# A change to a kernel

A Trainium2 kernel in raw Bass. Each change is traced through the code before it is run; then its result is given, and at the end why.

## The inputs

The reference program's inputs, by name, type and shape:

~~~text
x: float32 [32, 64, 256]
ctx_2048: float32 [32, 64, 256]
L0_ffn_router_weight: float32 [256, 64]
L0_ffn_gate_proj: float32 [64, 256, 96]
L0_ffn_up_proj: float32 [64, 256, 96]
L0_ffn_down_proj: float32 [64, 96, 256]
~~~

## The kernel

This version passes the check below. Parts that the changes do not touch are left out, as marked.

~~~python
from contextlib import ExitStack
import numpy as np
import concourse.bass as bass
from concourse import mybir
P = 128
BATCH, SEQ, D = 32, 64, 256
TOKENS = BATCH * SEQ
TILES = TOKENS // P
HALVES = P // SEQ
DC = D // P
EXPERTS, INNER, TOPK = 64, 96, 8
CAP = 2 * (512 * TOPK) // EXPERTS
ROW = D + EXPERTS
RING = 4
HOT = 12
PARTS = 3
XRING = 24
YRING = 8
LEAD = XRING - HOT
LEAST = 7
CLOSER = 10
TURN = 3
SUMS = 2
GROUP = 2
EARLY = GROUP * TILES
SLOTS = EARLY
LATE = 2
LATES = (EXPERTS - EARLY) // LATE
LATE_STEP = 3
FETCH = 8
SPIN_FIRST = 20
SPIN_COLS = 384
SPIN_RANK = (6, 2)
SPIN_INDEX = (0, 4, 0, 28)
EPS = 1e-5
KEY = TOKENS
MARK = -3.0e38
CHOSEN_KEY = 1 << 18
# ... lines 39 to 43 left out
ALU = mybir.AluOpType
ACT = mybir.ActivationFunctionType
AX = mybir.AxisListType
def build(nc, tok, wgu, wd, wr, out):
    table = nc.dram_tensor("table", [TOKENS + P, ROW], F32, kind="Internal").ap()
    sums = [nc.dram_tensor(f"sum{n}", [TOKENS + P, D], F32, kind="Internal").ap() for n in range(SUMS)]
    out_rows = out.rearrange("b s d -> (b s) d")
    with ExitStack() as ctx:
        def sb(name, shape, dt=F32):
            return ctx.enter_context(nc.sbuf_tensor(name, shape, dt))
        def sem(name):
            return ctx.enter_context(nc.semaphore(name))
        wgu_sb = sb("wgu_sb", [P, SLOTS, DC * 2 * INNER])
        wd_sb = sb("wd_sb", [INNER, SLOTS, D])
        wr_sb = sb("wr_sb", [P, DC, EXPERTS])
        tok_sb = sb("tok_sb", [P, TILES, 3 * D])
        xn = sb("xn", [P, 2, D])
        probs = sb("probs", [P, 2, HALVES * DC * D])
        vT = sb("vT", [P, 2, HALVES * DC * SEQ])
        mean_of = sb("mean_of", [P, P])
        zeros = sb("zeros", [P, ROW])
        xe = sb("xe", [P, XRING, ROW])
        xeT = sb("xeT", [P, 2, D])
        token_hot = sb("token_hot", [P, 2, HOT, P], BF16)
        token_of = sb("token_of", [P, HOT])
        within = sb("within", [P, P], F16)
        tile_no = sb("tile_no", [P, TILES])
        sg = sb("sg", [P, 2, INNER])
        h = sb("h", [P, 2, INNER])
        hT = sb("hT", [INNER, 2, P])
        row = sb("row", [P, RING, ROW])
        xnT = sb("xnT", [P, 2, D])
        slot_hot = sb("slot_hot", [P, 2, CAP, TOPK], F16)
        expert_hot = sb("expert_hot", [P, EXPERTS, TOPK], F16)
        expert_tok = sb("expert_tok", [P, 2, EXPERTS, TOPK], F16)
        ident = sb("ident", [P, P])
        before = sb("before", [P, P], BF16)
# ... lines 81 to 98 left out
        empty = sb("empty", [P, EXPERTS])[:, :]
        p_top = sb("p_top", [P, TILES, TOPK])
        p_toprec = sb("p_toprec", [P, TILES])
        e_top = sb("e_top", [P, TILES, TOPK])
        e_sum = sb("e_sum", [P, TILES])
        p_marked = sb("p_marked", [P, 2, EXPERTS])
        chosen = sb("chosen", [P, 2, EXPERTS], BF16)
        earlier = sb("earlier", [P, RING, EXPERTS], F16)
        dest = sb("dest", [P, 2, TOPK], I32)
        dest_parts = sb("dest_parts", [P, 2, 2, TOPK], I32)
        dest_half = sb("dest_half", [P, 2, 2, TOPK], F16)
        shift1 = sb("shift1", [P, 2])
        shift2 = sb("shift2", [P, 2])
        index = sb("index", [P, EXPERTS], U32)
        x1 = tok_sb[:, :, 0:D]
        ye = probs[:, :, :].rearrange("p a (n d) -> p (a n) d", d=D)
        ye_parts = tok_sb[:, 0:HOT, D:D + PARTS * D // 2].bitcast(BF16).rearrange("p e (k d) -> p e k d", d=D)
        pattern_of = [slot_no[:, :, :].rearrange("p a b -> p (a b)"), expert_no[:, :, :].rearrange("p a b -> p (a b)"),
                      earlier[:, 0, :], token_no[:, :], spare[:, :], tile_no[:, :]]
        first = SLOTS - 3 * len(pattern_of)
        patterns = [wgu_sb[:, first + 3 * n:first + 3 * n + 3, :].rearrange("p e f -> p (e f)")[:, 0:to.shape[1]].bitcast(I32)
                    for n, to in enumerate(pattern_of)]
        flat_w = wgu_sb[:, :, :].rearrange("p e f -> p (e f)")
        span = TOKENS // P * D
        last = [flat_w[:, n * span:(n + 1) * span].rearrange("p (t d) -> p t d", d=D) for n in range(SUMS)]
        ps = ctx.enter_context(nc.psum_tensor("ps", [P, 8, 512], F32))
        def scores_ps(t2):
            return ps[:, 2 * t2:2 * t2 + 2, :]
        mix_ps = ps[:, 4, 0:D]
        index_ps = ps[:, 5, 0:EXPERTS]
        spin_ps = ps[:, 5, 512 - SPIN_COLS:512]
        def xnT_ps(t2):
            return ps[:, 6 + t2, 0:D]
        def logits_ps(t2):
            return ps[:, 6 + t2, D:D + EXPERTS]
        rank_ps = ps[:, 4, D:D + EXPERTS]
        def xeT_ps(e2):
            return ps[:, e2, 0:D]
        def gu_ps(e2):
            return ps[:, 2 + e2, 0:2 * INNER]
        hT_ps = ps[0:INNER, 4, 0:P]
        def ye_ps(e):
            return ps[:, 5 + (e % 2 if e < HOT else 0), 0:D]
        rest_ps = ps[:, 7, 0:D]
        def comb_ps(t2):
            return ps[:, 6 + t2, 0:D]
        def token_in(t2):
            return ps[:, 6 + t2, D:D + TILES * HOT].rearrange("p (t e) -> p t e", e=HOT)
        tok_loaded = [sem(f"tok_loaded{t}") for t in range(TILES)]
        wr_loaded = sem("wr_loaded")
        weights_loaded = sem("weights_loaded")
# ... lines 150 to 174 left out
        slot_hot_ready, expert_hot_ready, expert_tok_ready, index_summed = map(sem, (
            "slot_hot_ready", "expert_hot_ready", "expert_tok_ready", "index_summed"))
        empty_ready, index_ready = map(sem, ("empty_ready", "index_ready"))
        gathered = [sem(f"gathered{r}") for r in range(XRING)]
        scattered = [sem(f"scattered{n}") for n in range(SUMS)]
        xeT_ready, xeT_copied, gu_ready, sg_ready, h_ready = map(sem, (
            "xeT_ready", "xeT_copied", "gu_ready", "sg_ready", "h_ready"))
        hT_ready, hT_copied, ye_ready, ye_copied = map(sem, ("hT_ready", "hT_copied", "ye_ready", "ye_copied"))
        high_ready, rest_ready, mid_ready, parts_ready = map(sem, (
            "high_ready", "rest_ready", "mid_ready", "parts_ready"))
        within_ready, token_of_ready, token_in_ready, token_hot_ready, comb_ready, comb_added = map(sem, (
            "within_ready", "token_of_ready", "token_in_ready", "token_hot_ready", "comb_ready", "comb_added"))
        LAST = 8
        last_loaded = [[sem(f"last_loaded{n}_{c}") for c in range(LAST)] for n in range(SUMS)]
        last_half = sem("last_half")
        last_added = sem("last_added")
        out_stored = sem("out_stored")
        block = ctx.enter_context(nc.Block())
        def run(step):
            for s in range(EXPERTS + 3):
                step(s, lambda lag: 0 <= s - lag < EXPERTS)
        def steps(step, before={}):
            for s in range(-3, TILES + 2):
                if s in before:
                    before[s]()
                step(s, lambda lag: 0 <= s - lag < TILES)
        def reused(eng, semaphore, i, ring, per=1):
            if i >= ring:
                eng.wait_ge(semaphore, per * (i - ring + 1))
        def dma_reused(eng, semaphores, i, ring):
            if i >= ring:
                eng.wait_ge(semaphores[i % ring], 16 * (i // ring))
        @block.sync
        def _(sp):
            table_of = table[0:TOKENS, :].rearrange("(p t) d -> t p d", p=P)
            def load(t):
                sp.dma_start(tok_sb[:, t, :], tok[t * P:(t + 1) * P, :]).then_inc(tok_loaded[t], 16)
            def clear(n):
                sp.dma_start(sums[n].rearrange("(a p) d -> p a d", p=P),
                             zeros[:, 0:D].unsqueeze(1).broadcast_to([P, TOKENS // P + 1, D])
                             ).then_inc(zeros_stored, 16)
            def publish(t):
                sp.wait_ge(shares_ready, t + 1)
                sp.wait_ge(row_ready, t + 1)
                sp.dma_start(table_of[t], row[:, t % RING, :]).then_inc(row_stored[t % RING], 16)
            def weights(e, count, loaded):
                w = e % SLOTS
                sp.dma_start(wgu_sb[:, w:w + count, :], wgu[:, e:e + count, :]).then_inc(loaded, 16)
                sp.dma_start(wd_sb[:, w:w + count, :], wd[:, e:e + count, :]).then_inc(loaded, 16)
            for t in range(4):
                load(t)
            sp.dma_start(wr_sb[:, :, :], wr).then_inc(wr_loaded, 16)
            for t in range(4, FETCH):
                load(t)
            sp.wait_ge(zeros_set, 1)
            sp.dma_start(table[TOKENS:TOKENS + P, :], zeros[:, :]).then_inc(zeros_stored, 16)
            clear(0)
            for t in range(TILES):
                if t + FETCH < TILES:
                    load(t + FETCH)
                weights(t * GROUP, GROUP, weights_loaded)
                if t == FETCH:
                    clear(1)
                if t >= 1:
                    publish(t - 1)
            publish(TILES - 1)
            for j in range(LATES):
                sp.wait_ge(ye_ready, LATE_STEP * j + LATE)
                weights(EARLY + j * LATE, LATE, late_loaded[j])
            sp_last = [a[0:TOKENS, :].rearrange("(p t) d -> p t d", p=P) for a in sums]
            out_view = out_rows.rearrange("(t p) d -> p t d", p=P)
            w = TILES // LAST
            for n in range(SUMS):
                sp.wait_ge(scattered[n], 16 * SCATTERS)
                for c in range(LAST):
                    sp.dma_start(last[n][:, c * w:(c + 1) * w, :], sp_last[n][:, c * w:(c + 1) * w, :]
                                 ).then_inc(last_loaded[n][c], 16)
            for c in range(LAST):
                sp.wait_ge(last_added, (c + 1) * w)
                sp.dma_start(out_view[:, c * w:(c + 1) * w, :], x1[:, c * w:(c + 1) * w, :]).then_inc(out_stored, 16)
            sp.wait_ge(out_stored, 16 * LAST)
        @block.gpsimd
        def _(pool):
            def rstd(t, a, mv_ready, mv, ve_ready, ve, rstd_ready, out_, shift_ready, shift, times):
                pool.wait_ge(mv_ready, t + 1)
                pool.tensor_scalar(ve[:, a:a + 1], mv[:, a, 1:2], EPS, times, ALU.add, ALU.mult).then_inc(ve_ready, 1)
                pool.wait_ge(ve_ready, t + 1)
                pool.tensor_tensor(out_, ve[:, a:a + 1], neg_half[:, :], ALU.pow).then_inc(rstd_ready, 1)
                pool.wait_ge(rstd_ready, t + 1)
                pool.tensor_scalar(shift[:, a:a + 1], mv[:, a, 0:1], out_, -1.0, ALU.mult, ALU.mult
                                   ).then_inc(shift_ready, 1)
            def rstd1_of(t):
                rstd(t, t % 2, mv1_ready, mv1, ve1_ready, ve1, rstd1_ready, rstd1[:, t % 2:t % 2 + 1], shift1_ready, shift1,
                     SCALE ** -2)
            def rstd2_of(t):
                rstd(t, t % 2, mv2_ready, mv2, ve2_ready, ve2, rstd2_ready, rstd2[:, t:t + 1], shift2_ready, shift2, 1.0)
# ... lines 271 to 295 left out
            def step(s, ok):
                if ok(0):
                    t, a = s, s % 2
                    pool.wait_ge(srec_ready, t + 1)
                    reused(pool, mix_ready, t, 2)
                    pool.tensor_tensor(vT[:, a, :].rearrange("p (n s) -> p n s", s=SEQ),
                                       tok_sb[:, t, 2 * D:3 * D].rearrange("p (n s) -> p n s", s=SEQ),
                                       srec[:, a, :].unsqueeze(2).broadcast_to([P, HALVES * DC, SEQ]), ALU.mult
                                       ).then_inc(vT_ready, 1)
                if ok(2):
                    t, a, r = s - 2, (s - 2) % 2, (s - 2) % RING
                    pool.wait_ge(chosen_ready, t + 1)
                    if t >= 1:
                        pool.wait_ge(earlier_ready, t)
                    reused(pool, rank_ready, t, RING - 1)
                    pool.tensor_tensor(earlier[:, (r + 1) % RING, :], earlier[:, r, :], chosen[:, a, :], ALU.add
                                       ).then_inc(earlier_ready, 1)
                if ok(-3) and s >= -1:
                    rstd1_of(s + 3)
                if ok(0):
                    rstd2_of(s)
            steps(step, {2: lambda: pool.wait_ge(const_ready, CONSTS)})
            def gather(e):
                r = e % XRING
                if e >= XRING:
                    pool.wait_ge(h_ready, e - XRING + 1)
                pool.indirect_dma_start(xe[:, r, :], None, table,
                                        bass.IndirectOffsetOnAxis(ap=index[:, e:e + 1], axis=0)
                                        ).then_inc(gathered[r], 16)
            def scatter(e):
                n, k = e % SUMS, e - HOT
                pool.wait_ge(ye_copied, k + 1)
                if k >= SUMS:
                    pool.wait_ge(scattered[n], 16 * (k // SUMS))
                pool.indirect_dma_start(sums[n], bass.IndirectOffsetOnAxis(ap=index[:, e:e + 1], axis=0),
                                        ye[:, k % YRING, :], None, compute_op=ALU.add
                                        ).then_inc(scattered[n], 16)
            pool.wait_ge(index_ready, 1)
            pool.wait_ge(zeros_stored, 16 * ZEROS)
            for r in range(RING):
                pool.wait_ge(row_stored[r], 16 * (TILES // RING))
            ahead = HOT + LEAD
            for e in range(ahead):
                gather(e)
            for e in range(HOT, EXPERTS):
                if ahead < EXPERTS and not (e % CLOSER == CLOSER - 1 and ahead - e > LEAST):
                    gather(ahead)
                    ahead += 1
                scatter(e)
            for n in range(SUMS):
                pool.wait_ge(scattered[n], 16 * SCATTERS)
        @block.vector
        def _(dve):
            dve.memset(zeros[:, :], 0.0).then_inc(zeros_set, 1)
            def step(s, ok):
                if ok(0):
                    t, a = s, s % 2
                    dve.wait_ge(probs_ready, HALVES * DC * (t + 1))
                    reused(dve, vT_ready, t, 2)
                    dve.reciprocal(srec[:, a, :], ssum[:, a, :]).then_inc(srec_ready, 1)
                if ok(-1):
# ... lines 357 to 361 left out
                if ok(1):
                    t = s - 1
                    dve.wait_ge(logits_ready, t + 1)
                    dve.max(p_top[:, t, :], logits_ps(t % 2)).then_inc(top_ready, 1)
                if ok(-3):
                    t, a = s + 3, (s + 3) % 2
                    dve.wait_ge(tok_loaded[t], 16)
                    reused(dve, xn_ready, t, 2)
                    dve.bn_stats(stats1[:, a, :], tok_sb[:, t, 0:D]).then_inc(stats1_ready, 1)
                if ok(1):
                    t, a = s - 1, (s - 1) % 2
# ... lines 373 to 378 left out
                if ok(1):
# ... lines 380 to 382 left out
                    reused(dve, earlier_ready, t, 2)
                    dve.tensor_scalar(chosen[:, a, :], p_marked[:, a, :], MARK, None, ALU.is_le).then_inc(chosen_ready, 1)
                    dve.wait_ge(rstd2_ready, t + 1)
                    reused(dve, shares_ready, t, 2)
                    dve.tensor_scalar(lbias[:, a:a + 1], p_top[:, t, 0:1], rstd2[:, t:t + 1], -1.0,
                                      ALU.mult, ALU.mult).then_inc(lbias_ready, 1)
                if ok(1):
                    t, a = s - 1, (s - 1) % 2
                    dve.wait_ge(rank_ready, t + 1)
                    dve.max(dest[:, a, :], rank_ps).then_inc(dest_ready, 1)
                if ok(0):
                    t = s
                    dve.wait_ge(mix_ready, t + 1)
                    dve.wait_ge(xn_ready, t + 1)
                    dve.tensor_tensor(x1[:, t, :], mix_ps, x1[:, t, :], ALU.add).then_inc(x1_ready, 1)
                if ok(0):
                    t, a = s, s % 2
                    dve.wait_ge(x1_ready, t + 1)
                    dve.bn_stats(stats2[:, a, :], x1[:, t, :]).then_inc(stats2_ready, 1)
                if ok(1):
                    t, a = s - 1, (s - 1) % 2
# ... lines 404 to 427 left out
            def constants():
                for n, to in enumerate(pattern_of):
                    dve.wait_ge(pattern_ready, n + 1)
                    dve.tensor_copy(to, patterns[n]).then_inc(const_ready, 1)
                dve.wait_ge(wr_mean_ready, 1)
                dve.tensor_tensor(wr_sb[:, :, :], wr_sb[:, :, :],
                                  logits_ps(1).unsqueeze(1).broadcast_to([P, DC, EXPERTS]), ALU.subtract
                                  ).then_inc(wr_centred, 1)
            steps(step, {0: constants, 1: lambda: dve.wait_ge(const_ready, CONSTS)})
            dve.tensor_scalar(within[:, :], slot_no[:, :, 0], float(TILES), None, ALU.mult).then_inc(within_ready, 1)
            dve.wait_ge(index_summed, TILES)
            dve.tensor_scalar(empty, index_ps, 0.0, spare[:, 0:1], ALU.is_equal, ALU.mult).then_inc(empty_ready, 1)
            dve.wait_ge(empty_ready, 1)
            dve.scalar_tensor_tensor(index[:, :], index_ps, -1.0, empty, ALU.add, ALU.add
                                     ).then_inc(index_ready, 1)
            dve.tensor_tensor(e_top[:, :, :], p_top[:, :, :], p_top[:, :, 0:1].broadcast_to([P, TILES, TOPK]), ALU.subtract
                              ).then_inc(below_ready, 1)
            dve.scalar_tensor_tensor(token_of[:, :], index_ps[:, 0:HOT], -1.0, empty[:, 0:HOT], ALU.add, ALU.add
                                     ).then_inc(token_of_ready, 1)
            dve.wait_ge(below_ready, 1)
            dve.tensor_tensor(e_top[:, :, :], e_top[:, :, :], rstd2[:, :].unsqueeze(2).broadcast_to([P, TILES, TOPK]), ALU.mult
                              ).then_inc(scaled_ready, 1)
            dve.wait_ge(token_of_ready, 1)
            for t2 in range(2):
                dve.tensor_tensor(token_in(t2), token_of[:, :].unsqueeze(1).broadcast_to([P, TILES, HOT]),
                                  tile_no[:, :].unsqueeze(2).broadcast_to([P, TILES, HOT]), ALU.subtract
                                  ).then_inc(token_in_ready, 1)
            dve.wait_ge(e_top_ready, 1)
            dve.reduce_sum(e_sum[:, :], e_top[:, :, :], axis=AX.X).then_inc(e_sum_ready, 1)
            dve.wait_ge(e_sum_ready, 1)
            dve.reciprocal(p_toprec[:, :], e_sum[:, :]).then_inc(toprec_ready, 1)
            dve.wait_ge(toprec_ready, 1)
            def step_e(s, ok):
                if s >= COMB and (s - COMB) % TURN == 0 and 1 <= (s - COMB) // TURN <= TILES:
                    t = (s - COMB) // TURN - 1
                    dve.wait_ge(comb_ready, t + 1)
                    dve.scalar_tensor_tensor(x1[:, t, :], comb_ps(t % 2), p_toprec[:, t:t + 1], x1[:, t, :], ALU.mult, ALU.add
                                             ).then_inc(comb_added, 1)
                if ok(4) and s - 4 < HOT:
                    e = s - 4
                    dve.wait_ge(mid_ready, e + 1)
                    dve.tensor_tensor(ye_parts[:, e, 2, :], rest_ps, ye_parts[:, e, 1, :], ALU.subtract
                                      ).then_inc(parts_ready, 1)
                if ok(2):
                    e, a = s - 2, (s - 2) % 2
                    dve.wait_ge(hT_ready, e + 1)
                    reused(dve, ye_ready, e, 2)
                    dve.tensor_copy(hT[:, a, :], hT_ps).then_inc(hT_copied, 1)
                if ok(3) and s - 3 < HOT:
                    e = s - 3
                    dve.wait_ge(high_ready, e + 1)
                    reused(dve, parts_ready, e, 1)
                    dve.tensor_tensor(rest_ps, ye_ps(e), ye_parts[:, e, 0, :], ALU.subtract).then_inc(rest_ready, 1)
                if s >= COMB - 2 and (s - COMB + 2) % TURN == 0 and (s - COMB + 2) // TURN < TILES:
                    t = (s - COMB + 2) // TURN
                    if t == 0:
                        dve.wait_ge(within_ready, 1)
                        dve.wait_ge(token_in_ready, 2)
                    reused(dve, comb_ready, t, 2)
                    dve.tensor_tensor(token_hot[:, t % 2, :, :], within[:, :].unsqueeze(1).broadcast_to([P, HOT, P]),
                                      token_in(t % 2)[:, t, :].unsqueeze(2).broadcast_to([P, HOT, P]), ALU.is_equal
                                      ).then_inc(token_hot_ready, 1)
                if ok(1):
                    e, a, r = s - 1, (s - 1) % 2, (s - 1) % XRING
                    dve.wait_ge(sg_ready, e + 1)
                    reused(dve, hT_ready, e, 2)
                    dve.scalar_tensor_tensor(h[:, a, :], gu_ps(a)[:, INNER:2 * INNER],
                                             xe[:, r, D + e:D + e + 1], sg[:, a, :], ALU.mult, ALU.mult
                                             ).then_inc(h_ready, 1)
            run(step_e)
            w = TILES // LAST
            for n in range(SUMS):
                for t in range(TILES):
                    dve.wait_ge(last_loaded[n][t // w], 16)
                    if n == 0:
                        dve.wait_ge(comb_added, t + 1)
                    else:
                        dve.wait_ge(last_half, t + 1)
                    dve.scalar_tensor_tensor(x1[:, t, :], last[n][:, t, :], p_toprec[:, t:t + 1], x1[:, t, :],
                                             ALU.mult, ALU.add).then_inc(last_half if n == 0 else last_added, 1)
        @block.scalar
        def _(act):
            def step(s, ok):
                if ok(-1):
                    t, a = s + 1, (s + 1) % 2
                    act.wait_ge(sbias_ready, t + 1)
                    reused(act, mix_ready, t, 2)
                    reused(act, srec_ready, t, 2)
                    for n in range(HALVES * DC):
                        act.activation(probs[:, a, n * D:(n + 1) * D],
                                       scores_ps(a)[:, n // DC, (n % DC) * D:(n % DC + 1) * D],
                                       ACT.Exp, bias=sbias[:, a, n:n + 1], accum_out=ssum[:, a, n:n + 1]
                                       ).then_inc(probs_ready, 1)
                if ok(1):
                    t, a, r = s - 1, (s - 1) % 2, (s - 1) % RING
                    act.wait_ge(lbias_ready, t + 1)
                    dma_reused(act, row_stored, t, RING)
                    act.activation(row[:, r, D:ROW], logits_ps(a), ACT.Exp, bias=lbias[:, a:a + 1],
                                   scale=rstd2[:, t:t + 1]).then_inc(shares_ready, 1)
                if ok(0):
                    t, a = s, s % 2
                    act.wait_ge(xnT_ready, t + 1)
                    reused(act, logits_ready, t, 2)
                    act.activation(xnT[:, a, :], xnT_ps(a), ACT.Copy).then_inc(xnT_copied, 1)
                if ok(-3):
                    t, a = s + 3, (s + 3) % 2
                    act.wait_ge(shift1_ready, t + 1)
                    reused(act, scores_ready, t, 2, DC)
                    act.activation(xn[:, a, :], tok_sb[:, t, 0:D], ACT.Identity, scale=rstd1[:, a:a + 1],
                                   bias=shift1[:, a:a + 1]).then_inc(xn_ready, 1)
                if ok(1):
                    t = s - 1
                    act.wait_ge(expert_hot_ready, t + 1)
                    reused(act, index_summed, t, 2)
                    act.activation(expert_tok[:, t % 2, :, :], expert_hot[:, :, :], ACT.Copy, scale=token_no[:, t:t + 1]
                                   ).then_inc(expert_tok_ready, 1)
                if ok(0):
                    t, a, r = s, s % 2, s % RING
                    act.wait_ge(shift2_ready, t + 1)
                    dma_reused(act, row_stored, t, RING)
                    act.activation(row[:, r, 0:D], x1[:, t, :], ACT.Identity, scale=rstd2[:, t:t + 1],
                                   bias=shift2[:, a:a + 1]).then_inc(row_ready, 1)
            steps(step, {1: lambda: act.wait_ge(const_ready, CONSTS)})
            act.wait_ge(scaled_ready, 1)
            act.activation(e_top[:, :, :], e_top[:, :, :], ACT.Exp).then_inc(e_top_ready, 1)
            def step_e(s, ok):
                if ok(3):
                    e, a, r = s - 3, (s - 3) % 2, (s - 3 - HOT) % YRING
                    act.wait_ge(ye_ready, e + 1)
                    if e < HOT:
                        act.activation(ye_parts[:, e, 0, :], ye_ps(e), ACT.Copy).then_inc(high_ready, 1)
                    else:
                        if e - HOT >= YRING:
                            act.wait_ge(scattered[a], ((e - HOT - YRING) // SUMS + 1) * 16)
                        act.activation(ye[:, r, :], ye_ps(e), ACT.Copy).then_inc(ye_copied, 1)
                if ok(0):
                    e, a = s, s % 2
                    act.wait_ge(xeT_ready, e + 1)
                    reused(act, gu_ready, e, 2)
                    act.activation(xeT[:, a, :], xeT_ps(a), ACT.Copy).then_inc(xeT_copied, 1)
                if ok(3) and s - 3 < HOT:
                    e = s - 3
                    act.wait_ge(rest_ready, e + 1)
                    act.activation(ye_parts[:, e, 1, :], rest_ps, ACT.Copy).then_inc(mid_ready, 1)
                if ok(1):
                    e, a = s - 1, (s - 1) % 2
                    act.wait_ge(gu_ready, e + 1)
                    reused(act, h_ready, e, 2)
                    act.activation(sg[:, a, :], gu_ps(a)[:, 0:INNER], ACT.Silu).then_inc(sg_ready, 1)
            run(step_e)
        @block.tensor
        def _(pe):
            def scores(t, c):
                a = t % 2
                if c == 0:
                    pe.wait_ge(xn_ready, t + 1)
                    reused(pe, probs_ready, t, 2, HALVES * DC)
                for b in range(HALVES):
                    rows = slice(b * SEQ, (b + 1) * SEQ)
                    mm = pe.matmul(scores_ps(a)[:, b, c * D:(c + 1) * D],
                                   tok_sb[rows, t, D + c * P:D + (c + 1) * P], xn[rows, a, :], start=True, stop=True)
                mm.then_inc(scores_ready, 1)
            def mix(t):
                a = t % 2
                pe.wait_ge(vT_ready, t + 1)
                if t >= 1:
                    pe.wait_ge(x1_ready, t)
                for c in range(DC):
                    for b in range(HALVES):
                        n = b * DC + c
                        mm = pe.matmul(mix_ps[b * SEQ:(b + 1) * SEQ, :], vT[:, a, n * SEQ:(n + 1) * SEQ],
                                       probs[:, a, n * D:(n + 1) * D], start=(c == 0), stop=(c == DC - 1))
                mm.then_inc(mix_ready, 1)
            def turn(t):
                a = t % 2
                pe.wait_ge(x1_ready, t + 1)
                reused(pe, shares_ready, t, 2)
                for c in range(DC):
                    mm = pe.transpose(xnT_ps(a)[:, c * P:(c + 1) * P], x1[:, t, c * P:(c + 1) * P], ident[:, :])
                mm.then_inc(xnT_ready, 1)
            def logits(t):
                a = t % 2
                pe.wait_ge(xnT_copied, t + 1)
                if t == 0:
                    pe.wait_ge(wr_centred, 1)
                for c in range(DC):
                    mm = pe.matmul(logits_ps(a), xnT[:, a, c * P:(c + 1) * P], wr_sb[:, c, :],
                                   start=(c == 0), stop=(c == DC - 1))
                mm.then_inc(logits_ready, 1)
            def rank(t):
                a, r = t % 2, t % RING
                pe.wait_ge(chosen_ready, t + 1)
                if t >= 1:
                    pe.wait_ge(earlier_ready, t)
                reused(pe, dest_ready, t, 1)
                pe.matmul(rank_ps, before[:, :], chosen[:, a, :], start=True, stop=False)
                pe.matmul(rank_ps, ones[:, :], earlier[:, r, :], start=False, stop=True).then_inc(rank_ready, 1)
            def index_add(t):
                a = t % 2
                pe.wait_ge(slot_hot_ready, t + 1)
                pe.wait_ge(expert_tok_ready, t + 1)
                for k in range(TOPK):
                    mm = pe.matmul(index_ps, slot_hot[:, a, :, k], expert_tok[:, a, :, k],
                                   start=False,
                                   stop=(t == TILES - 1 and k == TOPK - 1))
                mm.then_inc(index_summed, 1)
            def column_means():
                pe.wait_ge(mean_set, 1)
                pe.wait_ge(wr_loaded, 16)
                for c in range(DC):
                    mm = pe.matmul(logits_ps(1), mean_of[:, :], wr_sb[:, c, :], start=(c == 0), stop=(c == DC - 1))
                mm.then_inc(wr_mean_ready, 1)
            def spin(times):
                for _ in range(times):
                    pe.matmul(spin_ps, ones[:, :], ones[:, :].unsqueeze(1).broadcast_to([P, SPIN_COLS // P, P]),
                              start=False, stop=False)
            def step(s, ok):
                if s == 0:
                    column_means()
                if ok(0):
                    mix(s)
                if ok(1):
                    rank(s - 1)
                if ok(-2):
                    scores(s + 2, 0)
                if s >= TILES:
                    spin_late(SPIN_RANK[s - TILES])
                if ok(0):
                    if s == 0:
                        pe.wait_ge(const_ready, CONSTS)
                    turn(s)
                if ok(-2):
                    scores(s + 2, 1)
                if ok(0):
                    logits(s)
                if ok(2):
                    index_add(s - 2)
                if s >= TILES - 2:
                    spin_late(SPIN_INDEX[s - TILES + 2])
            def spin_late(times):
                for _ in range(times):
                    pe.matmul(ps[:, 0, 0:SPIN_COLS], ones[:, :], ones[:, :].unsqueeze(1).broadcast_to([P, SPIN_COLS // P, P]),
                              start=True, stop=True)
# ... lines 671 to 676 left out
            def step_e(s, ok):
                if ok(1) and s - 1 >= EARLY and (s - 1) % LATE == 0:
                    pe.wait_ge(late_loaded[(s - 1 - EARLY) // LATE], 32)
                if ok(3):
                    e, a = s - 3, (s - 3) % 2
                    pe.wait_ge(hT_copied, e + 1)
                    if e <= HOT:
                        reused(pe, rest_ready, e, 2)
                    else:
                        pe.wait_ge(ye_copied, e - HOT)
                    pe.matmul(ye_ps(e), hT[:, a, :], wd_sb[:, e % SLOTS, :], start=True, stop=True
                              ).then_inc(ye_ready, 1)
                if ok(0):
                    e, a, r = s, s % 2, s % XRING
                    pe.wait_ge(gathered[r], 16 * (e // XRING + 1))
                    reused(pe, xeT_copied, e, 2)
                    for c in range(DC):
                        mm = pe.transpose(xeT_ps(a)[:, c * P:(c + 1) * P], xe[:, r, c * P:(c + 1) * P], ident[:, :])
                    mm.then_inc(xeT_ready, 1)
                if ok(2):
                    e, a = s - 2, (s - 2) % 2
                    pe.wait_ge(h_ready, e + 1)
                    reused(pe, hT_copied, e, 1)
                    pe.transpose(hT_ps, h[:, a, :], ident[:, :]).then_inc(hT_ready, 1)
                if ok(1):
                    e, a = s - 1, (s - 1) % 2
                    pe.wait_ge(xeT_copied, e + 1)
                    reused(pe, h_ready, e, 2)
                    for c in range(DC):
                        mm = pe.matmul(gu_ps(a), xeT[:, a, c * P:(c + 1) * P],
                                       wgu_sb[:, e % SLOTS, c * 2 * INNER:(c + 1) * 2 * INNER],
                                       start=(c == 0), stop=(c == DC - 1))
                    mm.then_inc(gu_ready, 1)
                if 0 <= s - COMB < TURN * TILES:
                    t, third = (s - COMB) // TURN, (s - COMB) % TURN
                    if third == 0:
                        pe.wait_ge(parts_ready, HOT)
                        pe.wait_ge(token_hot_ready, t + 1)
                        reused(pe, comb_added, t, 2)
                    for k in range(third * HOT * PARTS // TURN, (third + 1) * HOT * PARTS // TURN):
                        mm = pe.matmul(comb_ps(t % 2), token_hot[:, t % 2, k // PARTS, :],
                                       ye_parts[:, k // PARTS, k % PARTS, :],
                                       start=(k == 0), stop=(k == HOT * PARTS - 1))
                    if third == TURN - 1:
                        mm.then_inc(comb_ready, 1)
            run(step_e)
CONSTS = 9
ZEROS = 3
SCATTERS = (EXPERTS - HOT) // SUMS
COMB = HOT + 5
KEY_BITS = KEY.bit_length() - 1
SCALE = float(D) ** -0.5
def kernel(**inputs):
    import concourse.bacc as _bacc
    from concourse.bass_utils import run_bass_kernel_spmd as _run
    x = np.asarray(inputs["x"]).reshape(TOKENS, D)
    c = np.asarray(inputs["ctx_2048"])
    cT = c.reshape(TILES, HALVES, SEQ, DC, P).transpose(0, 4, 1, 3, 2).reshape(TOKENS, D)
    gate, up = (np.asarray(inputs[n]).reshape(EXPERTS, DC, P, INNER) for n in ("L0_ffn_gate_proj", "L0_ffn_up_proj"))
    arrays = {
        "tok": np.concatenate([x, c.reshape(TOKENS, D), cT], axis=1),
        "wgu": np.stack([gate, up], axis=3).transpose(2, 0, 1, 3, 4).reshape(P, EXPERTS, DC * 2 * INNER),
        "wd": np.asarray(inputs["L0_ffn_down_proj"]).transpose(1, 0, 2),
        "wr": np.asarray(inputs["L0_ffn_router_weight"]).reshape(DC, P, EXPERTS).transpose(1, 0, 2),
    }
    arrays = {k: np.ascontiguousarray(v) for k, v in arrays.items()}
    nc = _bacc.Bacc("TRN2", target_bir_lowering=False, num_devices=1)
    args = [nc.dram_tensor(f"in_{k}", v.shape, F32, kind="ExternalInput").ap() for k, v in arrays.items()]
    out = nc.dram_tensor("out_x", (BATCH, SEQ, D), F32, kind="ExternalOutput").ap()
    build(nc, *args, out)
    r = _run(nc, [{f"in_{k}": v for k, v in arrays.items()}], core_ids=[0])
    return r.results[0]["out_x"]
~~~

## The check

Each version is built for the chip and then run in the instruction-level simulator with its race detector on. The run must end, and the outputs must be finite and agree with the reference within bounds. A version can fail by a data race, a semaphore race, a deadlock, NaN or inf, wrong values, a read of memory that it has not written, or a refusal by the build. The simulator fills memory that was never written with NaN and refuses most reads of bytes that still belong to an earlier tile. The race detector takes semaphore waits and drains, with what follows from them, as order. Queue order serves between TensorE's matmuls and transposes, except in the row-tile case below; on another engine it does not order a compute instruction's write after an earlier compute instruction's read, whatever the distance. It also counts as data races, when nothing orders them, two engines on one PSUM bank and 32-partition quadrant, reads included; two matmuls from different row tiles of one tiling mode into one bank and quadrant; and two Pool instructions in which different Q7 cores both read or both write the same 16 partitions, the cores being counted from each operand's start partition. A wait on an engine's compute instruction covers its earlier compute instructions. Most reads of SBUF or PSUM bytes last written under another tensor's name are refused, padding included.

## Change 1, to the kernel above

~~~diff
--- before.py
+++ after.py
@@ -17,9 +17,11 @@
 XRING = 24
 YRING = 8
 LEAD = XRING - HOT
-LEAST = 7
-CLOSER = 10
-TURN = 3
+LATE_HOT = 3
+COLD_END = EXPERTS - LATE_HOT
+HOTS = HOT + LATE_HOT
+PER_STEP = 13
+LATE_BANKS = 4
 SUMS = 2
 GROUP = 2
 EARLY = GROUP * TILES
@@ -65,7 +67,8 @@
         xe = sb("xe", [P, XRING, ROW])
         xeT = sb("xeT", [P, 2, D])
         token_hot = sb("token_hot", [P, 2, HOT, P], BF16)
-        token_of = sb("token_of", [P, HOT])
+        token_of = sb("token_of", [P, HOTS])
+        late_in = sb("late_in", [P, TILES, LATE_HOT])
         within = sb("within", [P, P], F16)
         tile_no = sb("tile_no", [P, TILES])
         sg = sb("sg", [P, 2, INNER])
@@ -111,8 +114,10 @@
         shift2 = sb("shift2", [P, 2])
         index = sb("index", [P, EXPERTS], U32)
         x1 = tok_sb[:, :, 0:D]
+        late_hot = [xe[:, t if t < TILES // 2 else t + TILES // 2, 0:LATE_HOT * P // 2].bitcast(BF16)
+                    .rearrange("p (e s) -> p e s", s=P) for t in range(TILES)]
         ye = probs[:, :, :].rearrange("p a (n d) -> p (a n) d", d=D)
-        ye_parts = tok_sb[:, 0:HOT, D:D + PARTS * D // 2].bitcast(BF16).rearrange("p e (k d) -> p e k d", d=D)
+        ye_parts = tok_sb[:, 0:HOTS, D:D + PARTS * D // 2].bitcast(BF16).rearrange("p e (k d) -> p e k d", d=D)
         pattern_of = [slot_no[:, :, :].rearrange("p a b -> p (a b)"), expert_no[:, :, :].rearrange("p a b -> p (a b)"),
                       earlier[:, 0, :], token_no[:, :], spare[:, :], tile_no[:, :]]
         first = SLOTS - 3 * len(pattern_of)
@@ -136,10 +141,16 @@
             return ps[:, e2, 0:D]
         def gu_ps(e2):
             return ps[:, 2 + e2, 0:2 * INNER]
+        def hot(e):
+            return e < HOT or e >= COLD_END
+        def part_of(e):
+            return e if e < HOT else HOT + e - COLD_END
         hT_ps = ps[0:INNER, 4, 0:P]
         def ye_ps(e):
-            return ps[:, 5 + (e % 2 if e < HOT else 0), 0:D]
+            return ps[:, 5 + (e % 2 if hot(e) else 0), 0:D]
         rest_ps = ps[:, 7, 0:D]
+        def late_ps(t):
+            return ps[:, t % LATE_BANKS, 0:D]
         def comb_ps(t2):
             return ps[:, 6 + t2, 0:D]
         def token_in(t2):
@@ -184,14 +195,16 @@
             "high_ready", "rest_ready", "mid_ready", "parts_ready"))
         within_ready, token_of_ready, token_in_ready, token_hot_ready, comb_ready, comb_added = map(sem, (
             "within_ready", "token_of_ready", "token_in_ready", "token_hot_ready", "comb_ready", "comb_added"))
+        late_in_ready, late_hot_ready, late_ready, late_added = map(sem, (
+            "late_in_ready", "late_hot_ready", "late_ready", "late_added"))
         LAST = 8
-        last_loaded = [[sem(f"last_loaded{n}_{c}") for c in range(LAST)] for n in range(SUMS)]
+        last_loaded = [tok_loaded[n * LAST:(n + 1) * LAST] for n in range(SUMS)]
         last_half = sem("last_half")
         last_added = sem("last_added")
         out_stored = sem("out_stored")
         block = ctx.enter_context(nc.Block())
         def run(step):
-            for s in range(EXPERTS + 3):
+            for s in range(EXPERTS + 4):
                 step(s, lambda lag: 0 <= s - lag < EXPERTS)
         def steps(step, before={}):
             for s in range(-3, TILES + 2):
@@ -244,8 +257,8 @@
             sp_last = [a[0:TOKENS, :].rearrange("(p t) d -> p t d", p=P) for a in sums]
             out_view = out_rows.rearrange("(t p) d -> p t d", p=P)
             w = TILES // LAST
-            for n in range(SUMS):
-                sp.wait_ge(scattered[n], 16 * SCATTERS)
+            for n in reversed(range(SUMS)):
+                sp.wait_ge(scattered[n], 16 * SCATTERS[n])
                 for c in range(LAST):
                     sp.dma_start(last[n][:, c * w:(c + 1) * w, :], sp_last[n][:, c * w:(c + 1) * w, :]
                                  ).then_inc(last_loaded[n][c], 16)
@@ -337,13 +350,13 @@
             ahead = HOT + LEAD
             for e in range(ahead):
                 gather(e)
-            for e in range(HOT, EXPERTS):
-                if ahead < EXPERTS and not (e % CLOSER == CLOSER - 1 and ahead - e > LEAST):
+            for e in range(HOT, COLD_END):
+                if ahead < EXPERTS:
                     gather(ahead)
                     ahead += 1
                 scatter(e)
             for n in range(SUMS):
-                pool.wait_ge(scattered[n], 16 * SCATTERS)
+                pool.wait_ge(scattered[n], 16 * SCATTERS[n])
         @block.vector
         def _(dve):
             dve.memset(zeros[:, :], 0.0).then_inc(zeros_set, 1)
@@ -442,14 +455,19 @@
                                      ).then_inc(index_ready, 1)
             dve.tensor_tensor(e_top[:, :, :], p_top[:, :, :], p_top[:, :, 0:1].broadcast_to([P, TILES, TOPK]), ALU.subtract
                               ).then_inc(below_ready, 1)
-            dve.scalar_tensor_tensor(token_of[:, :], index_ps[:, 0:HOT], -1.0, empty[:, 0:HOT], ALU.add, ALU.add
+            dve.scalar_tensor_tensor(token_of[:, 0:HOT], index_ps[:, 0:HOT], -1.0, empty[:, 0:HOT], ALU.add, ALU.add
                                      ).then_inc(token_of_ready, 1)
+            dve.scalar_tensor_tensor(token_of[:, HOT:HOTS], index_ps[:, COLD_END:EXPERTS], -1.0, empty[:, COLD_END:EXPERTS],
+                                     ALU.add, ALU.add).then_inc(token_of_ready, 1)
             dve.wait_ge(below_ready, 1)
             dve.tensor_tensor(e_top[:, :, :], e_top[:, :, :], rstd2[:, :].unsqueeze(2).broadcast_to([P, TILES, TOPK]), ALU.mult
                               ).then_inc(scaled_ready, 1)
-            dve.wait_ge(token_of_ready, 1)
+            dve.wait_ge(token_of_ready, 2)
+            dve.tensor_tensor(late_in[:, :, :], token_of[:, HOT:HOTS].unsqueeze(1).broadcast_to([P, TILES, LATE_HOT]),
+                              tile_no[:, :].unsqueeze(2).broadcast_to([P, TILES, LATE_HOT]), ALU.subtract
+                              ).then_inc(late_in_ready, 1)
             for t2 in range(2):
-                dve.tensor_tensor(token_in(t2), token_of[:, :].unsqueeze(1).broadcast_to([P, TILES, HOT]),
+                dve.tensor_tensor(token_in(t2), token_of[:, 0:HOT].unsqueeze(1).broadcast_to([P, TILES, HOT]),
                                   tile_no[:, :].unsqueeze(2).broadcast_to([P, TILES, HOT]), ALU.subtract
                                   ).then_inc(token_in_ready, 1)
             dve.wait_ge(e_top_ready, 1)
@@ -458,35 +476,44 @@
             dve.reciprocal(p_toprec[:, :], e_sum[:, :]).then_inc(toprec_ready, 1)
             dve.wait_ge(toprec_ready, 1)
             def step_e(s, ok):
-                if s >= COMB and (s - COMB) % TURN == 0 and 1 <= (s - COMB) // TURN <= TILES:
-                    t = (s - COMB) // TURN - 1
-                    dve.wait_ge(comb_ready, t + 1)
-                    dve.scalar_tensor_tensor(x1[:, t, :], comb_ps(t % 2), p_toprec[:, t:t + 1], x1[:, t, :], ALU.mult, ALU.add
-                                             ).then_inc(comb_added, 1)
-                if ok(4) and s - 4 < HOT:
-                    e = s - 4
-                    dve.wait_ge(mid_ready, e + 1)
-                    dve.tensor_tensor(ye_parts[:, e, 2, :], rest_ps, ye_parts[:, e, 1, :], ALU.subtract
+                for t in range(TILES):
+                    if s == last_step(t) + 1:
+                        dve.wait_ge(comb_ready, t + 1)
+                        dve.scalar_tensor_tensor(x1[:, t, :], comb_ps(t % 2), p_toprec[:, t:t + 1], x1[:, t, :],
+                                                 ALU.mult, ALU.add).then_inc(comb_added, 1)
+                if ok(4) and hot(s - 4):
+                    i = part_of(s - 4)
+                    dve.wait_ge(mid_ready, i + 1)
+                    dve.tensor_tensor(ye_parts[:, i, 2, :], rest_ps, ye_parts[:, i, 1, :], ALU.subtract
                                       ).then_inc(parts_ready, 1)
                 if ok(2):
                     e, a = s - 2, (s - 2) % 2
                     dve.wait_ge(hT_ready, e + 1)
                     reused(dve, ye_ready, e, 2)
                     dve.tensor_copy(hT[:, a, :], hT_ps).then_inc(hT_copied, 1)
-                if ok(3) and s - 3 < HOT:
-                    e = s - 3
-                    dve.wait_ge(high_ready, e + 1)
-                    reused(dve, parts_ready, e, 1)
-                    dve.tensor_tensor(rest_ps, ye_ps(e), ye_parts[:, e, 0, :], ALU.subtract).then_inc(rest_ready, 1)
-                if s >= COMB - 2 and (s - COMB + 2) % TURN == 0 and (s - COMB + 2) // TURN < TILES:
-                    t = (s - COMB + 2) // TURN
-                    if t == 0:
-                        dve.wait_ge(within_ready, 1)
-                        dve.wait_ge(token_in_ready, 2)
-                    reused(dve, comb_ready, t, 2)
-                    dve.tensor_tensor(token_hot[:, t % 2, :, :], within[:, :].unsqueeze(1).broadcast_to([P, HOT, P]),
-                                      token_in(t % 2)[:, t, :].unsqueeze(2).broadcast_to([P, HOT, P]), ALU.is_equal
-                                      ).then_inc(token_hot_ready, 1)
+                if ok(3) and hot(s - 3):
+                    e, i = s - 3, part_of(s - 3)
+                    dve.wait_ge(high_ready, i + 1)
+                    reused(dve, parts_ready, i, 1)
+                    if i == HOT:
+                        dve.wait_ge(comb_added, TILES)
+                    dve.tensor_tensor(rest_ps, ye_ps(e), ye_parts[:, i, 0, :], ALU.subtract).then_inc(rest_ready, 1)
+                for t in range(TILES):
+                    if s == (COMB - 2 + t if t < 2 else last_step(t - 2) + 1):
+                        if t == 0:
+                            dve.wait_ge(within_ready, 1)
+                            dve.wait_ge(token_in_ready, 2)
+                        reused(dve, comb_ready, t, 2)
+                        dve.tensor_tensor(token_hot[:, t % 2, :, :], within[:, :].unsqueeze(1).broadcast_to([P, HOT, P]),
+                                          token_in(t % 2)[:, t, :].unsqueeze(2).broadcast_to([P, HOT, P]), ALU.is_equal
+                                          ).then_inc(token_hot_ready, 1)
+                if 0 <= s - LATE_HOT_STEP < TILES:
+                    t = (s - LATE_HOT_STEP + TILES // 2) % TILES
+                    if s == LATE_HOT_STEP:
+                        dve.wait_ge(late_in_ready, 1)
+                    for i in range(LATE_HOT):
+                        one = dve.tensor_scalar(late_hot[t][:, i, :], within[:, :], late_in[:, t, i:i + 1], None, ALU.is_equal)
+                    one.then_inc(late_hot_ready, 1)
                 if ok(1):
                     e, a, r = s - 1, (s - 1) % 2, (s - 1) % XRING
                     dve.wait_ge(sg_ready, e + 1)
@@ -496,15 +523,32 @@
                                              ).then_inc(h_ready, 1)
             run(step_e)
             w = TILES // LAST
-            for n in range(SUMS):
-                for t in range(TILES):
-                    dve.wait_ge(last_loaded[n][t // w], 16)
-                    if n == 0:
-                        dve.wait_ge(comb_added, t + 1)
-                    else:
-                        dve.wait_ge(last_half, t + 1)
-                    dve.scalar_tensor_tensor(x1[:, t, :], last[n][:, t, :], p_toprec[:, t:t + 1], x1[:, t, :],
-                                             ALU.mult, ALU.add).then_inc(last_half if n == 0 else last_added, 1)
+            def late_add(t):
+                dve.wait_ge(late_ready, t + 1)
+                if t >= LATE_AFTER:
+                    dve.wait_ge(last_half, t + 1)
+                dve.scalar_tensor_tensor(x1[:, t, :], late_ps(t), p_toprec[:, t:t + 1], x1[:, t, :],
+                                         ALU.mult, ALU.add).then_inc(late_added, 1)
+            def sum_add(n, t):
+                dve.wait_ge(last_loaded[n][t // w], 2 * 16)
+                dve.wait_ge(late_added, min(t + 1, LATE_AFTER) if n == 1 else t + 1)
+                if n == 0:
+                    dve.wait_ge(last_half, t + 1)
+                dve.scalar_tensor_tensor(x1[:, t, :], last[n][:, t, :], p_toprec[:, t:t + 1], x1[:, t, :],
+                                         ALU.mult, ALU.add).then_inc(last_half if n == 1 else last_added, 1)
+            first = LATE_AFTER - TILES // 2 + 1
+            for t in range(first):
+                late_add(t)
+            for i in range(TILES // 2):
+                if first + i < LATE_AFTER:
+                    late_add(first + i)
+                sum_add(1, 2 * i)
+                sum_add(1, 2 * i + 1)
+            for i in range(TILES // 2):
+                if LATE_AFTER + i < TILES:
+                    late_add(LATE_AFTER + i)
+                sum_add(0, 2 * i)
+                sum_add(0, 2 * i + 1)
         @block.scalar
         def _(act):
             def step(s, ok):
@@ -554,8 +598,8 @@
                 if ok(3):
                     e, a, r = s - 3, (s - 3) % 2, (s - 3 - HOT) % YRING
                     act.wait_ge(ye_ready, e + 1)
-                    if e < HOT:
-                        act.activation(ye_parts[:, e, 0, :], ye_ps(e), ACT.Copy).then_inc(high_ready, 1)
+                    if hot(e):
+                        act.activation(ye_parts[:, part_of(e), 0, :], ye_ps(e), ACT.Copy).then_inc(high_ready, 1)
                     else:
                         if e - HOT >= YRING:
                             act.wait_ge(scattered[a], ((e - HOT - YRING) // SUMS + 1) * 16)
@@ -565,10 +609,10 @@
                     act.wait_ge(xeT_ready, e + 1)
                     reused(act, gu_ready, e, 2)
                     act.activation(xeT[:, a, :], xeT_ps(a), ACT.Copy).then_inc(xeT_copied, 1)
-                if ok(3) and s - 3 < HOT:
-                    e = s - 3
-                    act.wait_ge(rest_ready, e + 1)
-                    act.activation(ye_parts[:, e, 1, :], rest_ps, ACT.Copy).then_inc(mid_ready, 1)
+                if ok(3) and hot(s - 3):
+                    i = part_of(s - 3)
+                    act.wait_ge(rest_ready, i + 1)
+                    act.activation(ye_parts[:, i, 1, :], rest_ps, ACT.Copy).then_inc(mid_ready, 1)
                 if ok(1):
                     e, a = s - 1, (s - 1) % 2
                     act.wait_ge(gu_ready, e + 1)
@@ -682,8 +726,12 @@
                     pe.wait_ge(hT_copied, e + 1)
                     if e <= HOT:
                         reused(pe, rest_ready, e, 2)
+                    elif e == COLD_END:
+                        pe.wait_ge(comb_added, TILES)
+                    elif e <= COLD_END + 1:
+                        pe.wait_ge(ye_copied, min(e, COLD_END) - HOT)
                     else:
-                        pe.wait_ge(ye_copied, e - HOT)
+                        pe.wait_ge(rest_ready, part_of(e) - 1)
                     pe.matmul(ye_ps(e), hT[:, a, :], wd_sb[:, e % SLOTS, :], start=True, stop=True
                               ).then_inc(ye_ready, 1)
                 if ok(0):
@@ -707,23 +755,34 @@
                                        wgu_sb[:, e % SLOTS, c * 2 * INNER:(c + 1) * 2 * INNER],
                                        start=(c == 0), stop=(c == DC - 1))
                     mm.then_inc(gu_ready, 1)
-                if 0 <= s - COMB < TURN * TILES:
-                    t, third = (s - COMB) // TURN, (s - COMB) % TURN
-                    if third == 0:
+                for g in range(max(s - COMB, 0) * PER_STEP, min(max(s - COMB + 1, 0) * PER_STEP, TILES * HOT * PARTS)):
+                    t, k = g // (HOT * PARTS), g % (HOT * PARTS)
+                    if g == 0:
                         pe.wait_ge(parts_ready, HOT)
+                    if k == 0:
                         pe.wait_ge(token_hot_ready, t + 1)
                         reused(pe, comb_added, t, 2)
-                    for k in range(third * HOT * PARTS // TURN, (third + 1) * HOT * PARTS // TURN):
-                        mm = pe.matmul(comb_ps(t % 2), token_hot[:, t % 2, k // PARTS, :],
-                                       ye_parts[:, k // PARTS, k % PARTS, :],
-                                       start=(k == 0), stop=(k == HOT * PARTS - 1))
-                    if third == TURN - 1:
+                    mm = pe.matmul(comb_ps(t % 2), token_hot[:, t % 2, k // PARTS, :], ye_parts[:, k // PARTS, k % PARTS, :],
+                                   start=(k == 0), stop=(k == HOT * PARTS - 1))
+                    if k == HOT * PARTS - 1:
                         mm.then_inc(comb_ready, 1)
             run(step_e)
+            pe.wait_ge(parts_ready, HOTS)
+            pe.wait_ge(late_hot_ready, TILES)
+            for t in range(TILES):
+                reused(pe, late_added, t, LATE_BANKS)
+                for k in range(LATE_HOT * PARTS):
+                    mm = pe.matmul(late_ps(t), late_hot[t][:, k // PARTS, :], ye_parts[:, HOT + k // PARTS, k % PARTS, :],
+                                   start=(k == 0), stop=(k == LATE_HOT * PARTS - 1))
+                mm.then_inc(late_ready, 1)
 CONSTS = 9
 ZEROS = 3
-SCATTERS = (EXPERTS - HOT) // SUMS
-COMB = HOT + 5
+SCATTERS = tuple((COLD_END - HOT + 1 - n) // SUMS for n in range(SUMS))
+COMB = HOT + 4
+LATE_HOT_STEP = 50
+LATE_AFTER = 14
+def last_step(t):
+    return COMB + ((t + 1) * HOT * PARTS - 1) // PER_STEP
 KEY_BITS = KEY.bit_length() - 1
 SCALE = float(D) ** -0.5
 def kernel(**inputs):
~~~

### Trace

1. The hunks in order.
 - Constants: `LATE_HOT = 3`, `COLD_END = 61`, `HOTS = 15`, `PER_STEP = 13`, `LATE_BANKS = 4`.
 - SBUF: `token_of` is widened to 15 columns, `late_in` is new, `late_hot` is a bf16 view of `xe` slots 0-7 and 16-23, and `ye_parts` covers 15 tiles of `tok_sb`.
 - PSUM: `ye_ps` of experts 61-63 alternates banks 5 and 6, and `late_ps` is banks 0-3.
 - Semaphores: four new ones; `last_loaded` becomes slices of `tok_loaded`; `run` goes to step 67.
 - Sync: loads sum 1 before sum 0, with per-sum `SCATTERS`.
 - Pool: scatters experts 12-60 and drops the CLOSER pause.
 - DVE: `late_in`, comb steps at 13 matmuls per step, late one-hots from step 50, a new final adding order.
 - ACT: `hot(e)` and `part_of(e)`.
 - PE: new waits before `ye_ps`, comb by `g`, a late loop after `run`.

2. Counts. Experts 12-60 are 49: even 12..60 gives 25, odd 13..59 gives 24. `(COLD_END - HOT + 1 - n) // SUMS` gives 50//2 = 25 and 49//2 = 24. `ye_copied` ends at 49. `high_ready`, `rest_ready`, `mid_ready` and `parts_ready` end at 15, through `part_of` 0..14. The final `parts_ready` is for e=63 under `ok(4)`, so s=67, which `range(EXPERTS + 4)` reaches. The counts agree.

3. Pool. Iteration e issues `gather(e+12)`, waiting on `h_ready` ≥ e-11, then `scatter(e)`, waiting on `ye_copied`. The copy of e needs PE step e+3, hence gather e+3, already issued. Gather 63 goes out at e=51. No cycle forms without CLOSER.

4. Can `late_hot` overwrite live `xe` data? At s=50, t=8 and slot 16, last used by expert 40; s=57 is t=15, slot 23, expert 47; s=58 is t=0, slot 0, expert 48; s=65 is t=7, expert 55. The PE transposes of expert 48 precede its `gu_ready`; ACT's `sg_ready` follows that, and DVE waited `sg_ready` at s=49. The gather finished before those transposes through `gathered[r]`. No expert beyond 63 refills a slot. The view covers columns 0-191, while DVE's own read is column 256+e. Closed, and the tensor name stays `xe`.

5. `late_in` is read as a per-partition scalar. The Trainium skill's Vector engine page warns that a following DVE instruction can read such a statistic stale without a semaphore; `dve.wait_ge(late_in_ready, 1)` at s=50 supplies it. `within_ready` was waited at s=14. Both `token_of` halves are covered by `token_of_ready` ≥ 2, and `empty_ready` precedes them. `within` reaches 127*16 = 2032, exact in fp16. The scalar is fp32 and `is_equal` writes bf16 to SBUF, which is legal.

6. Does the second `index_ps` read meet a PE write of bank 5? PE's first `ye_ps(0)` waits `hT_copied`, a later DVE instruction, and these DVE reads lie before its wait chain. The use of `SPIN_FIRST` lies in lines left out (671 to 676), so it is not judged.

7. Early token_hot. COMB is now 16, so t=0 is at s=14, reading bank 6, and t=1 at s=15, reading bank 7. At s=14 PE's `ye_ps(11)` is bank 6. DVE's `rest` for e=11 comes earlier in that step and waits `high_ready` ≥ 12, so the matmul and ACT's read are over. Experts 12 onward use bank 5. At s=15 the part of e=11 waits `mid_ready` ≥ 12 first, so ACT has left bank 7. PE's comb starts with `parts_ready` ≥ 12 and `token_hot_ready` ≥ 1. Both banks are clean.

8. Comb by hand. 16*36 = 576 matmuls; 576/13 needs 45 steps, s=16..60. `last_step`: t=0 is 18, t=1 is 21, t=13 is 54, t=15 is 60. Add 0 and token_hot 2 are at s=19; PE starts t=2 at g=72, s=21. Token_hot 15 is at 55; PE starts t=15 at g=540, s=57. In general the start of t+2 is at least `last_step(t)` + 2, while DVE acts at +1, so PE never waits for a DVE step that needs its own future. Within DVE's step the add precedes token_hot. Overwriting `token_hot` is held by `reused(dve, comb_ready, t, 2)`, and bank reuse by `comb_added`.

9. Late experts' banks. e=61 is bank 6: PE waits `comb_added` ≥ 16, set by DVE at s=61, before PE s=64. e=62 is bank 5: waits `ye_copied` ≥ 49, the copy of expert 60. e=63 is bank 6: waits `rest_ready` ≥ 13, the subtraction for e=61, which itself followed ACT's high copy. `rest_ps` in bank 7 first returns at i=12 after `dve.wait_ge(comb_added, TILES)`; each next one waits `parts_ready` ≥ i. The DVE subtractions take one PSUM input and one SBUF input.

10. A cycle at s=64? PE does ye(61), then hT(62). DVE takes hT(62), then rest(61) after ACT's high(61). ACT then does mid(61), then sg(63), and DVE h(63). ye(63) at PE s=66 needs rest(61) from DVE s=64. The chain moves forward throughout.

11. `ye_parts` tiles 12-14 reuse `tok_sb` columns 256-639. Their router-phase readers, PE `scores` and Pool `vT`, precede all expert work by the chain through `index_ready` and the gathers. `x1` is columns 0-255, untouched.

12. Late matmuls. `parts_ready` ≥ 15 implies DVE's h(63) and, through `mid_ready`, ACT's sg(63) and xeT copies, so banks 0-3 have no other reader. `late_hot_ready` ≥ 16 covers three writes per tile, the last one signalling for its predecessors. t=4 returns to bank 0 after `late_added` ≥ 1. ACT's parts 0 and 1 are covered through DVE's `mid_ready` wait.

13. Final adds. `first` = 14-8+1 = 7: late_add 0-6, then pairs i=0..7 with late_add 7-13 for i=0..6. sum_add(1,13) needs `late_added` ≥ 14, issued in that same trip. sum_add(1,14) needs min(15,14) = 14, and its earlier comb add was covered by the `comb_added` wait at s=64. late_add(14) and late_add(15) wait `last_half` 15 and 16. sum_add(0,15) waits `late_added` ≥ 16 and `last_half` ≥ 16. Each tile gets comb, late, sum 1 and sum 0 once, and the store waits `last_added`.

14. `tok_loaded` reuse. The first load gives 16 and DVE waited 16. The second load leaves only after `scattered[n]`, far behind that wait, and the new wait is `2 * 16`. Only one DMA is in flight on each, so the DMA page's shared-semaphore hazard does not arise.

15. Could the sum loads overwrite weights still in use? `last[1]` is flat columns 4096-8191, slots 10-21, experts 42-53; `last[0]` is slots 0-10, experts 32-42. Experts 60-63 sit in slots 28-31, beginning at column 10752. The scatters of 59 and 60 follow the gu matmuls of those lower experts. Closed. SBUF growth is 204 bytes, and the total cannot be formed because lines 81 to 98 are left out.

16. Weighing. No fault was found in the printed lines. The riskiest new access is the write of `late_hot` into `xe` from step 50, closed by `dve.wait_ge(sg_ready, e + 1)` in the earlier trips; next is bank 6 for expert 61, closed by `pe.wait_ge(comb_added, TILES)`. The remaining doubt is the unseen spin lines and the small SBUF margin. The forecast is a pass.

Verdict before the run: it passes the check (chance of passing: 87 in 100).

### Result

The version passed the check. It also gave the right result on a Trainium2 chip.

## Why change 1 passed

A near version deadlocked:

~~~text
DeadlockException: Deadlock detected!
simulate(): machine quiescent with 7 timeline(s) still parked — deadlock:
  Core 0: DVE waits for an instruction of its own.
  Core 0: DVE is stuck at I-2369 (TensorScalarPtr, kernel.py:537): late_added (Sem238) is 13 and must be >= 14. DVE I-2371 (TensorScalarPtr, kernel.py:530) would add 1, but comes 1 instruction after this wait, on the same engine; 2 more instructions would add to it.
[cut]
~~~

From that version to this one:

~~~diff
--- before.py
+++ after.py
@@ -537,9 +537,10 @@
                 dve.scalar_tensor_tensor(x1[:, t, :], last[n][:, t, :], p_toprec[:, t:t + 1], x1[:, t, :],
                                          ALU.mult, ALU.add).then_inc(last_half if n == 1 else last_added, 1)
-            first = LATE_AFTER - TILES // 2
+            first = LATE_AFTER - TILES // 2 + 1
             for t in range(first):
                 late_add(t)
             for i in range(TILES // 2):
-                late_add(first + i)
+                if first + i < LATE_AFTER:
+                    late_add(first + i)
                 sum_add(1, 2 * i)
                 sum_add(1, 2 * i + 1)
~~~

The place most easily broken is the order of the final adds on DVE. `sum_add(1, t)` waits for `late_added` of `min(t + 1, LATE_AFTER)`, and the only increments come from `late_add` on that same engine, so each must be issued before the wait that needs it.

With `first = LATE_AFTER - TILES // 2 + 1`, that is 7, `late_add` 0 to 6 run first and trip i adds tile 7 + i. The count at trip i is 8 + i, up to 14 at i = 6. There `sum_add(1, 13)` needs 14 and finds 14; trip 7 again needs 14. The guard `if first + i < LATE_AFTER:` leaves tiles 14 and 15 for the last loop.

The near version started at 6, so trip 6 had 7 + 6 = 13 adds when `sum_add(1, 13)` asked for 14. Its message says this: I-2369 finds `late_added` at 13, and I-2371 on DVE, one instruction later, would add 1. By the loop order I-2371 is likely `late_add(13)`; the two more increments are `late_add(14)` and `late_add(15)`.

The rule comes from the code and the message: an in-order engine cannot pass a wait whose only increment it issues later. The one changed hunk supplies the missing add. The chip run was right too.

The trace in hindsight. Step 13 decided it: it recounted `first` as 7 and found `sum_add(1,13)` needing 14 adds, issued by trip 6. Step 16 named the `late_hot` write as the riskiest access; the near run shows the add order failing instead.

Step 3 has one false detail: "needs PE step e+3, hence gather e+3". In PE step e+3 the `ok(3)` block with `ye_ps(e)` comes before the `ok(0)` transposes that wait on gather e+3, so only gathers up to e+2 are needed. The conclusion stands, since gather e+12 is issued before `scatter(e)`. Step 7's "Experts 12 onward use bank 5" holds only for experts 12 to 60 and 62, since `ye_ps` puts 61 and 63 in bank 6, as step 9 says; its conclusion about s=14 and s=15 stands.

Step 6 left the spin lines open and step 15 the space total; the pass settles both for the build and the checker.

To carry over. When adds on one engine are reordered and wait on a count that the same engine raises, tabulate the count before each wait, trip by trip, up to the last trip where the required value still grows.
